# A change to a kernel

A Trainium2 kernel in raw Bass. Each change is traced through the code before it is run; then its result is given, and at the end why.

## The inputs

From the reference program:

~~~python
kernel_name = 'mk_recurrent_d4_jaxref_r8_4d6f2a'
~~~

The reference program's inputs, by name, type and shape:

~~~text
L0_attn_x: float32 [16, 256, 128]
L0_attn_Wq: float32 [128, 512]
L0_attn_Wk: float32 [128, 512]
L0_attn_Wv: float32 [128, 512]
L0_attn_betas: float32 [1, 8, 1, 64]
L0_attn_Wo: float32 [512, 128]
L0_ffn_W_fc: float32 [512, 128]
L0_ffn_ln_w: float32 [512]
L0_ffn_ln_b: float32 [512]
L0_ffn_W_proj: float32 [128, 512]
L1_attn_W_qkv: float32 [128, 384]
L1_attn_b_qkv: float32 [384]
L1_attn_W_proj: float32 [128, 128]
L1_attn_b_proj: float32 [128]
L1_ffn_router_kernel_DE: float32 [128, 8]
L1_ffn_kernel_gating_EDF: float32 [8, 128, 256]
L1_ffn_kernel_up_EDF: float32 [8, 128, 256]
L1_ffn_kernel_down_EFD: float32 [8, 256, 128]
L2_attn_Wq: float32 [128, 128]
L2_attn_bq: float32 [128]
L2_attn_Wk: float32 [128, 128]
L2_attn_bk: float32 [128]
L2_attn_Wv: float32 [128, 128]
L2_attn_bv: float32 [128]
L2_attn_Wo: float32 [128, 128]
L2_attn_bo: float32 [128]
L2_attn_beta: float32 [1]
L2_ffn_wg: float32 [128, 8]
L2_ffn_w1: float32 [8, 128, 512]
L2_ffn_b1: float32 [8, 512]
L2_ffn_w2: float32 [8, 512, 128]
L2_ffn_b2: float32 [8, 128]
L3_attn_in_proj_w: float32 [512, 128]
L3_attn_conv_w: float32 [256, 4]
L3_attn_conv_b: float32 [256]
L3_attn_x_proj_w: float32 [96, 256]
L3_attn_dt_proj_w: float32 [256, 64]
L3_attn_dt_proj_b: float32 [256]
L3_attn_A_log: float32 [256, 16]
L3_attn_D: float32 [256]
L3_attn_out_proj_w: float32 [128, 256]
L3_ffn_Wq: float32 [128, 128]
L3_ffn_bq: float32 [128]
L3_ffn_Wk: float32 [128, 128]
L3_ffn_bk: float32 [128]
L3_ffn_Wv: float32 [128, 128]
L3_ffn_bv: float32 [128]
L3_ffn_Wo: float32 [128, 128]
L3_ffn_bo: float32 [128]
L3_ffn_Wg: float32 [128, 8]
L3_ffn_bg: float32 [8]
L3_ffn_W1: float32 [8, 128, 512]
L3_ffn_b1: float32 [8, 512]
L3_ffn_W2: float32 [8, 512, 128]
L3_ffn_b2: float32 [8, 128]
L3_ffn_g1: float32 [128]
L3_ffn_be1: float32 [128]
L3_ffn_g2: float32 [128]
L3_ffn_be2: float32 [128]
~~~

## The kernel

This version passes the check below. Parts that the changes do not touch are left out, as marked.

~~~python
from contextlib import ExitStack
import concourse.bass as bass
from concourse import mybir
ALU = mybir.AluOpType
ACT = mybir.ActivationFunctionType
AX = mybir.AxisListType.X
F32 = mybir.dt.float32
P = 128
NSEQ, T, D = 16, 256, 128
TILES = T // P
LN_EPS = 1e-5
LAYERS = 4
# ... lines 13 to 19 left out
ROWS = 32
GR = ROWS // HD1
def later(n):
    return not isinstance(n, int) or n > 0
# ... lines 24 to 27 left out
def layer_norm_buffers(nc, ctx, c):
    c.stats = ctx.enter_context(nc.sbuf_tensor("ln_stats", [P, TILES, 6], F32))
    c.meanvar = ctx.enter_context(nc.sbuf_tensor("ln_meanvar", [P, TILES, 2], F32))
# ... lines 31 to 33 left out
    c.xn = ctx.enter_context(nc.sbuf_tensor("xn", [P, TILES, D], F32))
# ... lines 35 to 38 left out
    before = nc.snapshot_sems()
# ... lines 40 to 42 left out
class NormSems:
    def __init__(self, sem, name):
        self.var_ready = sem(name + "_var_ready")
        self.rstd_ready = sem(name + "_rstd_ready")
# ... lines 47 to 56 left out
def norm_power(nc, c, s, m):
    nc.gpsimd.wait_ge(s.var_ready, m + 1)
    nc.gpsimd.tensor_tensor(c.rstd[:, :], c.var_eps[:, :], c.minus_half[:, 0:TILES], ALU.pow).then_inc(s.rstd_ready, 1)
def norm_apply(nc, c, s, m, first):
    nc.vector.wait_ge(s.rstd_ready, m + 1)
# ... lines 62 to 64 left out
        done = nc.vector.tensor_scalar(c.xn[:, a, :], c.x[:, 2 * m + a, :], c.meanvar[:, a, 0:1],
                                       c.rstd[:, a:a + 1], ALU.subtract, ALU.mult)
# ... lines 67 to 70 left out
        done = nc.tensor.transpose(bank[:, a * P:(a + 1) * P], c.xn[:, a, :], c.ident[:, :])
# ... lines 72 to 87 left out
SG = 4
# ... lines 89 to 111 left out
def route_exp(nc, r, n):
    nc.scalar.wait_ge(r.shifted, n + 1)
    nc.scalar.activation(r.logits[:, :, :], r.logits[:, :, :], ACT.Exp).then_inc(r.exped, 1)
# ... lines 115 to 138 left out
def setup(nc, ctx, ctx01, A, c):
    def sb_all(name, shape):
        return ctx.enter_context(nc.sbuf_tensor(name, shape, F32))
    def sb(name, shape):
        return ctx01.enter_context(nc.sbuf_tensor(name, shape, F32))
# ... lines 144 to 154 left out
    c.same_head = sb_all("same_head", [P, 3, P])
# ... lines 156 to 190 left out
    with ExitStack() as tmp:
        wfc = tmp.enter_context(nc.sbuf_tensor("wfc", [P, F0 // P, D], F32))
        wproj = tmp.enter_context(nc.sbuf_tensor("wproj", [P, F0], F32))
        ones = tmp.enter_context(nc.sbuf_tensor("ones", [P, P], F32))
# ... lines 195 to 200 left out
        def _(sp):
# ... lines 202 to 235 left out
            sp.dma_start(c.x2_sorted.rearrange("(t p) d -> p t d", p=P),
                         c.x[:, TILES * NSEQ:TILES * NSEQ + 1, :].to_broadcast([P, TILES * NSEQ + RT2, D])).then_inc(c.x2_zeroed, 16)
            sp.dma_start(c.y2_sorted[TRASH2:, :].rearrange("(a p) d -> p a d", p=P),
                         c.x[:, TILES * NSEQ:TILES * NSEQ + 1, :].to_broadcast([P, RT2, D])).then_inc(c.w2_loaded, 16)
# ... lines 240 to 292 left out
        def _(pe):
            pe.wait_ge(consts_made, 1)
            pe.wait_ge(abs_sums, 1)
            nc.tensor.matmul(bank[2][:, 0:2], ones[:, :], sums[:, :], start=True, stop=True).then_inc(totals, 1)
# ... lines 297 to 301 left out
def layer0(nc, c):
    with ExitStack() as ctx:
        def sb(name, shape):
            return ctx.enter_context(nc.sbuf_tensor("a0_" + name, shape, F32))
        def sem(name):
            return layer_semaphore(nc, "l0_" + name)
        bank = [ctx.enter_context(nc.psum_tensor(f"l0_bank{i}", [P, 512], F32)) for i in range(8)]
        hid_bank, dot_bank, mem_bank, proj_bank = bank[0:2], bank[2:4], bank[4:6], bank[6:8]
        qk = sb("qk", [P, NCH0, 2, T])
# ... lines 311 to 323 left out
        rden = sb("rden", [P, 2, TILES, HALF0])
# ... lines 325 to 327 left out
        attT = sb("attT", [P, TILES, NCH0, P])
# ... lines 329 to 340 left out
        v_in_psum = sem("v_in_psum")
        v_taken = sem("v_taken")
# ... lines 343 to 370 left out
        def _(pe):
            def turn_x(m):
                if later(m):
                    pe.wait_ge(mem_taken, 2 * m)
                norm_transpose(nc, c, s, m, proj_bank[0])
            def project_qk(m, j):
                if j == 0:
                    pe.wait_ge(xnT_copied, m + 1)
                else:
                    pe.wait_ge(qk_copied, NCH0 * m + j - 1 if j >= 2 else NCH0 * m) if later(m) or j >= 2 else None
                cols = slice(j * P, (j + 1) * P)
                b = proj_bank[(j + 1) % 2]
                nc.tensor.matmul(b[:, 0:T], c.wq0[:, cols], c.xnT[:, :], start=True, stop=True)
                nc.tensor.matmul(b[:, T:2 * T], c.wk0[:, cols], c.xnT[:, :],
                                 start=True, stop=True).then_inc(qk_in_psum, 1)
            def project_v(m, a):
                pe.wait_ge(qk_copied, NCH0 * m + 3 + a)
                nc.tensor.matmul(proj_bank[(a + 1) % 2][:, :], c.xnT[:, a * P:(a + 1) * P], c.wv0[:, :],
                                 start=True, stop=True).then_inc(v_in_psum, 1)
            pe.sem_inc(mem_taken, 1)
            pe.sem_inc(dot_taken, 1)
            pe.sem_inc(sz_taken, TILES)
            turn_x(0)
            for j in range(NCH0):
                project_qk(0, j)
            for a in range(TILES):
                project_v(0, a)
            with pe.Fori(0, NSEQ) as n:
                def own_scores():
                    for odd in range(2):
                        rows = slice(DK0 * odd, DK0 * odd + DK0)
                        for ag in range(AG):
                            a, pair = divmod(ag, H0 // 2)
                            for g in range(P // SEG):
                                t0 = a * P + g * SEG
                                done = nc.tensor.matmul(
                                    dot_bank[odd][g * SEG:(g + 1) * SEG, ag * SEG:(ag + 1) * SEG],
                                    qk[rows, pair, 0, t0:t0 + SEG], qk[rows, pair, 1, t0:t0 + SEG],
# ... lines 409 to 427 left out
                def memory_out(hd):
                    if hd == 0:
                        pe.wait_ge(v_taken, TILES * n + TILES)
# ... lines 431 to 471 left out
                def project_out(a):
# ... lines 473 to 476 left out
                    for j in range(NCH0):
                        done = nc.tensor.matmul(mem_bank[a][:, D:2 * D], attT[:, a, j, :], c.wo0[:, j, :],
# ... lines 479 to 503 left out
                for j in range(NCH0):
                    project_qk(n + 1, j)
                for a in range(TILES):
                    turn_attention(a)
                for a in range(TILES):
                    project_v(n + 1, a)
                    project_out(a)
        @block.scalar
        def _(act):
            def copy_qk(m, j):
                if later(m) and j == 0:
                    act.wait_ge(scores_in_psum, 2 * m)
                act.wait_ge(qk_in_psum, NCH0 * m + j + 1)
                nc.scalar.activation(qk[:, j, :, :].rearrange("p a t -> p (a t)"), proj_bank[(j + 1) % 2][:, :],
                                     ACT.Copy).then_inc(qk_copied, 1)
            def exp_low(m, j):
                act.wait_ge(low_ready, NCH0 * m + j + 1)
                nc.scalar.activation(low[:, j % 2, :], low[:, j % 2, :], ACT.Exp).then_inc(low_exp, 1)
# ... lines 522 to 527 left out
            with act.Fori(0, NSEQ) as n:
                def copy_hT(a):
                    act.wait_ge(hT_in_psum, TILES * n + a + 1)
                    for j in range(KF):
                        done = nc.scalar.activation(hT[:, a, j, :], mem_bank[a][:, j * P:(j + 1) * P], ACT.Identity,
                                                    bias=c.lnb0[:, j:j + 1], scale=c.lnw0[:, j:j + 1])
                    done.then_inc(hT_copied, 1)
                def copy_attT(a):
                    act.wait_ge(attT_in_psum, TILES * n + a + 1)
                    nc.scalar.activation(attT[:, a, :, :].rearrange("p c t -> p (c t)"), mem_bank[a][:, :],
                                         ACT.Copy).then_inc(attT_copied, 1)
                def half_tanh(a):
                    act.wait_ge(sz_in_psum, TILES * n + a + 1)
                    nc.scalar.activation(th[:, a, :], mem_bank[a][:, 0:D], ACT.Tanh, scale=0.5).then_inc(th_ready, 1)
                for a in range(TILES):
                    act.wait_ge(shifted_ready, TILES * n + a + 1)
                    rows = shifted[:, a, :, :].rearrange("p h k -> p (h k)")
                    nc.scalar.activation(rows, rows, ACT.Exp, scale=DK0 ** -0.5).then_inc(exp_ready, 1)
# ... lines 546 to 571 left out
        def _(dve):
# ... lines 573 to 577 left out
            def take_low(m, j):
                dve.wait_ge(qk_copied, NCH0 * m + j + 1)
                v.tensor_scalar(low[:, j % 2, :], qk[:, j, :, :].rearrange("p a t -> p (a t)"), 0.0, None,
                                ALU.min).then_inc(low_ready, 1)
            def elu_plus_1(m, j):
                dve.wait_ge(low_exp, NCH0 * m + j + 1)
                v.scalar_tensor_tensor(
                    out=pos[:, j, :, :].rearrange("p a t -> p (a t)"),
                    in0=qk[:, j, :, :].rearrange("p a t -> p (a t)"), scalar=0.0,
# ... lines 587 to 599 left out
            with dve.Fori(0, NSEQ) as n:
                def take_v(a):
                    dve.wait_ge(v_in_psum, TILES * n + a + 1)
                    b = proj_bank[(a + 1) % 2]
                    v.tensor_tensor(vdot[:, a, :], b[:, :], c.gate1m[:, :], ALU.mult)
                    v.tensor_tensor(vmem[:, a, :, 0:DK0], b[:, :].rearrange("p (h v) -> p h v", h=H0),
                                    c.gate[:, :].rearrange("p (h v) -> p h v", h=H0), ALU.mult).then_inc(v_taken, 1)
# ... lines 607 to 616 left out
                def share_memory(half):
                    dve.wait_ge(mem_used, H0 * n + (half + 1) * HALF0)
                    banks = proj_bank if half == 0 else hid_bank
                    mem = [b[:, 0:HALF0 * W0].rearrange("p (h v) -> p h v", v=W0) for b in banks]
                    for a in range(TILES):
                        v.reciprocal(rden[:, half, a, :], mem[a][:, :, DK0])
                    v.drain()
                    for a in range(TILES):
                        done = v.tensor_tensor(part[:, half, a, :, :], mem[a][:, :, 0:DK0],
                                               bcast(rden[:, half, a, :], DK0), ALU.mult)
                    done.then_inc(mem_taken, 1)
                def combine(half):
                    lo, heads = half * HALF0 * DK0, slice(half * HALF0, (half + 1) * HALF0)
                    col = (1 - half) * HALF0 * DK0
# ... lines 631 to 634 left out
                    if half == 1:
                        done.then_inc(dot_taken, 1)
                    v.drain()
                    for a in range(TILES):
                        done = v.tensor_tensor(att[:, a, lo:lo + HALF0 * DK0].rearrange("p (h v) -> p h v", v=DK0),
                                               part[:, half, a, :, :], part2[:, a, :, :], ALU.add)
                    if half == 1:
# ... lines 642 to 668 left out
                v.reciprocal(recip[:, :, :].rearrange("p a h -> p (a h)"),
# ... lines 670 to 701 left out
def layer1(nc, c):
    with ExitStack() as ctx:
        def sb(name, shape, dtype=F32):
            return ctx.enter_context(nc.sbuf_tensor("b1_" + name, shape, dtype))
        def sem(name):
            return layer_semaphore(nc, "l1_" + name)
# ... lines 708 to 763 left out
        s_in_psum = sem("s_in_psum")
# ... lines 765 to 772 left out
        def _(pe):
# ... lines 774 to 783 left out
            def route(m):
                pe.wait_ge(read[2], PERB * m + 1)
                for a in range(TILES):
                    done = nc.tensor.matmul(bank[2][:, a * E1:(a + 1) * E1], c.xnT[:, a * P:(a + 1) * P],
                                            c.router1[:, :], start=True, stop=True)
                done.then_inc(logits_in_psum, 1)
            for i in range(8):
                pe.sem_inc(read[i], 1)
# ... lines 792 to 795 left out
            route(0)
            with pe.Fori(0, NSEQ) as n:
# ... lines 798 to 863 left out
                route(n + 1)
# ... lines 865 to 872 left out
                done.then_inc(s_in_psum, 1)
        @block.scalar
        def _(act):
            act.wait_ge(zeroed, 1)
            norm_copy(nc, c, s, 0, bank[5], read[5])
            with act.Fori(0, NSEQ) as n:
                def tanh_gate(k):
                    act.wait_ge(hidden_in_psum, CH * n + k + 1)
                    nc.scalar.activation(th[:, k % 2, :], bank[5 + k % 2][:, 0:T], ACT.Tanh, scale=0.5)\
                        .then_inc(th_ready, 1)
                def exp_scores(h):
                    act.wait_ge(read[1 + h % 2], PERB * n + h // 2 + 3)
                    for a, cols in enumerate((slice(0, P), slice(P, 3 * P))):
                        done = nc.scalar.activation(neg[:, h % RP, cols], neg[:, h % RP, cols], ACT.Exp,
                                                    bias=nmax[:, h % RP, a:a + 1], scale=-1.0,
# ... lines 888 to 903 left out
                for i in range(GR):
                    nc.scalar.activation(qT[:, i, :], bank[0][:, 0:T], ACT.Copy, scale=c.row_mask[:, i:i + 1])\
# ... lines 906 to 908 left out
                for k in range(H1 + 2):
# ... lines 910 to 913 left out
                    if k == 0:
                        act.wait_ge(diff_ready, n + 1)
                        nc.scalar.activation(ediff[:, :], diff[:, :], ACT.Exp).then_inc(ediff_ready, 1)
# ... lines 917 to 921 left out
                nc.scalar.activation(th_z[:, :, :], acc[:, :, :], ACT.Tanh, scale=0.5).then_inc(th_z_ready, 1)
# ... lines 923 to 930 left out
        def _(dve):
# ... lines 932 to 962 left out
            with dve.Fori(0, NSEQ) as n:
# ... lines 964 to 1000 left out
                for k in range(H1):
# ... lines 1002 to 1008 left out
                    if k == 0:
# ... lines 1010 to 1012 left out
                        nc.vector.reciprocal(first[:, :], ediff1[:, :])
# ... lines 1014 to 1036 left out
                nc.vector.reciprocal(recip[:, :, :], total[:, :, :])
# ... lines 1038 to 1046 left out
                dve.wait_ge(s_in_psum, n + 1)
                nc.vector.tensor_tensor(s_out[:, :, :], bank[0][:, 0:TILES * D].rearrange("p (a d) -> p a d", d=D),
                                        c.bproj1[:, :].unsqueeze(1).to_broadcast([P, TILES, D]), ALU.add)\
# ... lines 1050 to 1057 left out
def l2_memory(nc, ctx, c):
# ... lines 1059 to 1062 left out
    c.gate_all2 = ctx.enter_context(nc.sbuf_tensor("l2_gate_all", [P, NTK], F32))
    c.slot_all2 = ctx.enter_context(nc.sbuf_tensor("l2_slot_all", [P, NTK], mybir.dt.uint32))
def l2_attention(nc, c):
    with ExitStack() as ctx:
        def sb(name, shape, dtype=F32):
            return ctx.enter_context(nc.sbuf_tensor("c2_" + name, shape, dtype))
        def sem(name):
            return layer_semaphore(nc, "l2_" + name)
        RB, RT = RB2, RT2
        ROUND = 2 * RB
        assert NSEQ == 2 * ROUND
        turn_bank, lg_bank, cnt_bank, qk_bank, v_bank, att_bank, den_bank, s_bank = (
            ctx.enter_context(nc.psum_tensor(f"l2_{k}_bank", [P, 512], F32))
            for k in ("turn", "lg", "cnt", "qk", "v", "att", "den", "s"))
        ones = sb("ones", [P, T])
        wT = sb("wT", [P, 4, P])
        proj = sb("proj", [P, 4, P])
        brow = sb("brow", [P, 4, P])
        bcol = sb("bcol", [P, 4])
        nbeta = sb("nbeta", [P, 1])
        xn = sb("xn", [P, ROUND, TILES, D])
        xnT = sb("xnT", [P, 2, T])
        qk = sb("qk", [P, 2, 2, T])
# ... lines 1086 to 1091 stand in the diff
        most, total, top, recip, place, gate = (sb(k, [P, RT]) for k in ("most", "total", "top", "recip", "place", "gate"))
        order = sb("order", [P, RT, E2])
        mask = sb("mask", [P, RT + 1, E2])
        rank_e = sb("rank_e", [P, RT, E2])
        rank, fits, where = (sb(k, [P, RT]) for k in ("rank", "fits", "where"))
        slot = sb("slot", [P, 2, RT], mybir.dt.uint32)
        seen = sb("seen", [P, E2])
        from_end = sb("from_end", [P, E2])
        trash = sb("trash", [P, RT])
        var_ready = sem("var_ready")
        rstd_ready = sem("rstd_ready")
        xn_ready = sem("xn_ready")
        xnT_in_psum = sem("xnT_in_psum")
        xnT_ready = sem("xnT_ready")
# ... lines 1106 to 1110 left out
        logits_in_psum = sem("logits_in_psum")
        logits_taken = sem("logits_taken")
        logits_exped = sem("logits_exped")
        mask_ready = sem("mask_ready")
        count_in_psum = sem("count_in_psum")
        count_taken = sem("count_taken")
        qk_in_psum = sem("qk_in_psum")
        qk_exped = sem("qk_exped")
        qk_ready = sem("qk_ready")
        v_in_psum = sem("v_in_psum")
# ... lines 1121 to 1126 stand in the diff
        s_taken = sem("s_taken")
        slots_ready = sem("slots_ready")
        scattered = sem("scattered")
        xn_free = sem("xn_free")
        trash_loaded = sem("trash_loaded")
        act_step = sem("act_step")
        pool_step = sem("pool_step")
        block = ctx.enter_context(nc.Block())
        @block.sync
        def _(sp):
# ... lines 1137 to 1142 left out
        def _(pe):
# ... lines 1144 to 1148 left out
            for i in range(4):
                done = nc.tensor.transpose(v_bank[:, i * P:(i + 1) * P], brow[:, i, :], c.ident[:, :])
            done.then_inc(biases_turned, 1)
            def turn(m, q):
                pe.wait_ge(xn_ready, m + 1)
                if later(m):
                    pe.wait_ge(xnT_ready, m)
                for a in range(TILES):
                    done = nc.tensor.transpose(turn_bank[:, a * P:(a + 1) * P], xn[:, q, a, :], c.ident[:, :])
                done.then_inc(xnT_in_psum, 1)
            def route(m, q, batch):
                pe.wait_ge(xnT_ready, m + 1)
                if q % RB == 0 and later(m):
                    pe.wait_ge(logits_taken, batch)
                for a in range(TILES):
                    t = TILES * (q % RB) + a
# ... lines 1165 to 1177 stand in the diff
                    done = nc.tensor.matmul(v_bank[:, i * T:(i + 1) * T], proj[:, 2 + i, :], xnT[:, q % 2, :],
                                            start=True, stop=True)
# ... lines 1180 to 1202 stand in the diff
                                         mask[:, :, :].rearrange("p t e -> p (t e)"), start=True, stop=False)
                        for t in range(RT):
                            done = nc.tensor.matmul(cnt_bank[:, (t + 1) * E2:(RT + 1) * E2], ones[:, 0:P],
# ... lines 1206 to 1217 stand in the diff
            nc.scalar.activation(c.beta[:, :], c.beta[:, :], ACT.Exp).then_inc(beta_exp, 1)
            def copy_xnT(m, q):
                act.wait_ge(xnT_in_psum, m + 1)
# ... lines 1221 to 1234 stand in the diff
                act.wait_ge(s_in_psum, m + 1)
                act.sem_inc(act_step, 1)
                nc.scalar.activation(c.s_all2[:, bass.ds(TILES * m, TILES), :],
                                     s_bank[:, 0:TILES * D].rearrange("p (a d) -> p a d", d=D), ACT.Copy)\
                    .then_inc(s_taken, 1)
            load_exp_ln(nc)
            copy_xnT(0, 0)
# ... lines 1242 to 1255 stand in the diff
            def power(m):
# ... lines 1257 to 1276 stand in the diff
        def _(dve):
            v = nc.vector
            dve.wait_ge(trash_loaded, 16)
            v.memset(seen[:, :], 0.0)
            v.memset(ones[:, :], 1.0)
            v.memset(mask[:, RT, :], 0.0)
            v.tensor_scalar(from_end[:, :], c.iota8[:, :], -float(E2), None, ALU.add)
            dve.sem_inc(count_taken, 1)
            dve.sem_inc(xn_free, 1)
            dve.sem_inc(qcum_ready, 1)
            dve.wait_ge(weights_turned, 1)
            v.tensor_copy(wT[:, :, :], qk_bank[:, :].rearrange("p (i d) -> p i d", i=4))
            v.drain()
            for dst, src in ((proj, [wT[:, i, :] for i in range(3)]),
# ... lines 1291 to 1304 left out
            for i in range(4):
                col = v_bank[:, i * P:i * P + 1]
                if i < 2:
                    v.tensor_scalar(bcol[:, i:i + 1], col, nbeta[:, 0:1], None, ALU.mult)
                else:
                    v.tensor_copy(bcol[:, i:i + 1], col)
            v.drain().then_inc(attention_ready, 2)
            def stats_one(m):
                for a in range(TILES):
                    v.bn_stats(c.stats[:, a, :], c.x[:, TILES * m + a, :])
            def stats_two():
                for a in range(TILES):
                    v.bn_aggr(c.meanvar[:, a, :], c.stats[:, a, :])
            def stats_three():
                v.tensor_scalar(c.var_eps[:, :], c.meanvar[:, :, 1], LN_EPS, None, ALU.add).then_inc(var_ready, 1)
            def stats(m):
                stats_one(m)
                v.drain()
                stats_two()
# ... lines 1324 to 1330 stand in the diff
                done.then_inc(xn_ready, 1)
            def shift_logits(n):
                rows = lg_bank[:, 0:RT * E2].rearrange("p (t e) -> p t e", e=E2)
                dve.wait_ge(logits_in_psum, n + 1)
                v.tensor_reduce(most[:, :], rows, AX, ALU.max)
                v.drain()
                v.tensor_tensor(logits[:, :, :], rows, bcast(most[:, :], E2), ALU.subtract).then_inc(logits_taken, 1)
            def find_best(batch):
                dve.wait_ge(logits_exped, batch + 1)
# ... lines 1340 to 1343 left out
                v.reciprocal(recip[:, :], total[:, :])
                v.drain()
                v.scalar_tensor_tensor(out=order[:, :, :], in0=order[:, :, :], scalar=-float(E2),
                                       in1=c.iota8[:, :].unsqueeze(1).to_broadcast([P, RT, E2]),
# ... lines 1348 to 1352 left out
                v.tensor_tensor(mask[:, 0:RT, :], from_end[:, :].unsqueeze(1).to_broadcast([P, RT, E2]),
                                bcast(place[:, :], E2), ALU.is_equal).then_inc(mask_ready, 1)
            def find_slots(batch, half):
                dve.wait_ge(count_in_psum, batch + 1)
                v.tensor_tensor(rank_e[:, :, :], cnt_bank[:, 0:RT * E2].rearrange("p (t e) -> p t e", e=E2),
                                seen[:, :].unsqueeze(1).to_broadcast([P, RT, E2]), ALU.add)
                v.drain()
                v.tensor_tensor(rank_e[:, :, :], rank_e[:, :, :], mask[:, 0:RT, :], ALU.mult)
                v.tensor_tensor(seen[:, :], seen[:, :], cnt_bank[:, RT * E2:(RT + 1) * E2], ALU.add)\
                    .then_inc(count_taken, 1)
                v.drain()
                v.tensor_reduce(rank[:, :], rank_e[:, :, :], AX, ALU.add)
                v.drain()
                v.tensor_scalar(fits[:, :], rank[:, :], float(CAP2), None, ALU.is_le)
                v.scalar_tensor_tensor(out=where[:, :], in0=place[:, :], scalar=float(CAP2), in1=rank[:, :],
                                       op0=ALU.mult, op1=ALU.add)
                v.drain()
                v.scalar_tensor_tensor(out=where[:, :], in0=where[:, :], scalar=float(E2 * CAP2 - 1),
                                       in1=trash[:, :], op0=ALU.add, op1=ALU.subtract)
                v.tensor_tensor(c.gate_all2[:, bass.ds(RT * batch, RT)], gate[:, :], fits[:, :], ALU.mult)
                v.drain()
                v.tensor_tensor(where[:, :], where[:, :], fits[:, :], ALU.mult)
                v.drain()
                v.tensor_tensor(where[:, :], where[:, :], trash[:, :], ALU.add)
# ... lines 1377 to 1420 stand in the diff
            return ctx.enter_context(nc.sbuf_tensor("c2e_" + name, shape, dtype))
        def sem(name):
            return layer_semaphore(nc, "l2e_" + name)
        NT = NSEQ * T // TPB
        KF = F2 // P
        XB = 4
        turn_bank = [ctx.enter_context(nc.psum_tensor(f"c2e_turn{i}", [P, 512], F32)) for i in range(2)]
        hid_bank = [ctx.enter_context(nc.psum_tensor(f"c2e_hid{i}", [P, KF, T], F32)) for i in range(2)]
        y_bank = [ctx.enter_context(nc.psum_tensor(f"c2e_y{i}", [P, 512], F32)) for i in range(2)]
# ... lines 1430 to 1443 left out
        def _(sp):
            def rows(dram, t):
                return dram[TPB * t:TPB * (t + 1), :].rearrange("(a p) d -> p a d", p=P)
            for t in range(NT):
                if t >= XB:
                    sp.wait_ge(xgT_in_psum, t - XB + 1)
                sp.dma_start(xg[:, t % XB, :, :], rows(c.x2_sorted, t)).then_inc(xg_loaded[t % XB], 16)
# ... lines 1451 to 1460 left out
        def _(pe):
            def turn(t):
                pe.wait_ge(xg_loaded[t % XB], 16 * (t // XB + 1))
                if t >= 2:
                    pe.wait_ge(xgT_ready, t - 1)
                for a in range(TILES):
                    done = nc.tensor.transpose(turn_bank[t % 2][:, a * P:(a + 1) * P], xg[:, t % XB, a, :], c.ident[:, :])
                done.then_inc(xgT_in_psum, 1)
# ... lines 1469 to 1488 left out
            turn(0)
            turn(1)
            up(0)
            for t in range(NT):
                if t + 2 < NT:
                    turn(t + 2)
# ... lines 1495 to 1510 left out
        def _(dve):
# ... lines 1512 to 1519 left out
            for t in range(NT):
# ... lines 1521 to 1526 left out
                nc.vector.tensor_tensor(yo[:, t % 2, :, :], y_bank[t % 2][:, 0:TILES * D].rearrange("p (a d) -> p a d", d=D),
                                        c.b22[:, e, :].unsqueeze(1).to_broadcast([P, TILES, D]), ALU.add)\
                    .then_inc(yo_ready, 1)
def l2_combine(nc, c):
    with ExitStack() as ctx:
        G = 4
        NGR = TILES * NSEQ // G
        YB = 4
        def sb(name, shape, dtype=F32):
            return ctx.enter_context(nc.sbuf_tensor("c2c_" + name, shape, dtype))
        def sem(name):
            return layer_semaphore(nc, "l2c_" + name)
# ... lines 1539 to 1546 left out
        def _(pool):
            for g in range(NGR):
                if g >= YB:
                    pool.wait_ge(z_ready, g - YB + 1)
                for i in range(G):
                    nc.gpsimd.indirect_dma_start(yg[:, g % YB, i, :], None, c.y2_sorted,
                                                 bass.IndirectOffsetOnAxis(ap=c.slot_all2[:, G * g + i:G * g + i + 1], axis=0))\
                        .then_inc(yg_loaded[g % YB], 16)
        @block.scalar
        def _(act):
            for g in range(NGR):
# ... lines 1558 to 1560 left out
                for i in range(G):
                    t = G * g + i
                    done = nc.scalar.activation(z[:, g % 2, i, :], yg[:, g % YB, i, :], ACT.Silu,
                                                scale=c.gate_all2[:, t:t + 1])
                done.then_inc(z_ready, 1)
        @block.vector
        def _(dve):
            v = nc.vector
            for g in range(NGR):
                tiles = slice(G * g, G * (g + 1))
                v.tensor_tensor(c.s_all2[:, tiles, :], c.s_all2[:, tiles, :],
                                c.w2["bo"][:, :].unsqueeze(1).to_broadcast([P, G, D]), ALU.add)
                dve.wait_ge(z_ready, g + 1)
                v.drain()
                v.tensor_tensor(z[:, g % 2, :, :], z[:, g % 2, :, :], c.s_all2[:, tiles, :], ALU.mult)
                v.drain()
                v.tensor_tensor(c.x[:, tiles, :], c.x[:, tiles, :], z[:, g % 2, :, :], ALU.add).then_inc(closed, 1)
def layer3_weights(nc, ctx, A, c):
    def sb(name, shape):
        return ctx.enter_context(nc.sbuf_tensor("w3_" + name, shape, F32))
# ... lines 1581 to 1610 left out
def layer3(nc, c):
    w = c.w3
    with ExitStack() as ctx:
        def sb(name, shape, dtype=F32):
            return ctx.enter_context(nc.sbuf_tensor("d3_" + name, shape, dtype))
        def sem(name):
            return layer_semaphore(nc, "l3_" + name)
# ... lines 1618 to 1633 left out
        xn = sb("xn2", [P, 2, TILES, D])
# ... lines 1635 to 1660 left out
        qk = sb("qk", [P, TILES, 2, H3, ROWS])
# ... lines 1662 to 1668 left out
        resid = c.xn
        x1 = sb("x1", [P, TILES, D])
        x1T = yT
        rows = acc = c.same_head[:, 0:TILES, :]
        s_out, th_z, u = yT[:, :].rearrange("p (a d) -> p a d", d=D), x1, y
        stats = sb("stats", [P, TILES, 6])
# ... lines 1675 to 1691 left out
        xnT_ready = sem("xnT_ready")
# ... lines 1693 to 1714 left out
        rstd_ready = sem("rstd_ready")
# ... lines 1716 to 1750 left out
        s_in_psum = sem("s_in_psum")
        s_taken = sem("s_taken")
# ... lines 1753 to 1756 left out
        def _(pe):
            wqkv = w.qkv[:, :, :].rearrange("p i d -> p (i d)")
            def turn_x(m, par):
                pe.wait_ge(s.xn_ready, m + 1)
                for a in range(TILES):
                    done = nc.tensor.transpose(bank[:, 5, a * P:(a + 1) * P], xn[:, par, a, :], c.ident[:, :])
# ... lines 1763 to 1789 left out
            def turn_heads(i, banks):
                for j in range(NBLK):
                    for a in range(TILES):
                        cols = slice(j % 2 * T + a * P, j % 2 * T + (a + 1) * P)
                        done = nc.tensor.transpose(banks[:, j // 2, cols],
                                                   qk[:, a, i, GR * j:GR * (j + 1), :].rearrange("p h w -> p (h w)"),
# ... lines 1796 to 1827 left out
            def out_rows(m):
# ... lines 1829 to 1833 left out
                done.then_inc(s_in_psum, 1)
# ... lines 1835 to 1859 left out
            pe.wait_ge(xnT_ready, 1)
# ... lines 1861 to 1866 left out
            with pe.Fori(0, NSEQ // 4) as m:
                for q in range(4):
                    n, par = 4 * m + q, q % 2
                    def heads_out(blk):
                        pe.wait_ge(probs_ready, HP * n + 2 * blk + 2)
                        if blk == 2:
                            pe.wait_ge(s_taken, n + 1)
# ... lines 1874 to 1915 left out
                    pe.wait_ge(xnT_ready, n + 2)
# ... lines 1917 to 1962 left out
        def _(act):
            v = nc.scalar
            def copy_xnT(m):
                act.wait_ge(s.xnT_in_psum, m + 1)
                v.activation(xnT, bank[:, 5, 0:T], ACT.Copy).then_inc(xnT_ready, 1)
# ... lines 1968 to 1984 left out
            def copy_xdbl(m):
                act.wait_ge(xdbl_in_psum, m + 1)
                if later(m):
                    act.wait_ge(bc_stored, 16 * m)
                v.activation(xdbl[:, :], bank[0:XD, 2, 0:T], ACT.Copy).then_inc(xdbl_ready, 1)
            def log_part(m, j):
# ... lines 1991 to 1993 left out
                v.activation(dneg[:, :, :], dneg[:, :, :], ACT.Exp)
                v.drain()
                v.activation(dneg[:, :, :], dneg[:, :, :], ACT.Ln, bias=1.0).then_inc(dlog_ready, 1)
            def decays(m, g, i):
# ... lines 1998 to 2001 left out
                for k in range(SG):
                    done = v.activation(dA[i][:, g % (NG - 1), k, 1:T], delta[:, i, 1:T], ACT.Exp,
                                        scale=negA[:, i, SG * g + k:SG * g + k + 1])
                done.then_inc(dA_ready, 1)
            def exp_scores(n, p):
# ... lines 2007 to 2009 left out
                v.activation(probs[:, p % PS, :, :], back[:, 2 * (p % 2):2 * (p % 2) + 2, :], ACT.Exp,
                             scale=float(HD3) ** -0.5).then_inc(probs_ready, 1)
# ... lines 2012 to 2016 left out
            v.activation(negA[:, :, :], w.A_log[:, :, :], ACT.Exp).then_inc(a_exp, 1)
            copy_xnT(0)
# ... lines 2019 to 2027 left out
            with act.Fori(0, NSEQ // 4) as m:
                for q in range(4):
# ... lines 2030 to 2039 left out
                    for p in range(2, HP):
                        exp_scores(n, p)
                        if p == 6:
                            copy_xnT(n + 1)
# ... lines 2044 to 2068 left out
                    v.activation(th_z[:, :, :], rows[:, :, :], ACT.Tanh, scale=0.5).then_inc(th_z_ready, 1)
                    for p in range(2):
                        exp_scores(n + 1, p)
                    act.wait_ge(s_in_psum, n + 1)
                    v.activation(s_out[:, :, :], bank[:, 7, 0:TILES * D].rearrange("p (a d) -> p a d", d=D), ACT.Copy)\
                        .then_inc(s_taken, 1)
        @block.gpsimd
        def _(pool):
            wide_bo = w.bo[:, :].unsqueeze(1).to_broadcast([P, TILES, D])
            def residual(m, par):
                pool.wait_ge(s.xn_ready, m + 1)
                pool.wait_ge(rows_ready, m + 1)
                nc.gpsimd.tensor_tensor(resid[:, :, :], xn[:, par, :, :], wide_bo, ALU.add).then_inc(resid_ready, 1)
            def inner_power(count):
                pool.wait_ge(var_ready, count)
                nc.gpsimd.tensor_tensor(rstd[:, :], var_eps[:, :], c.minus_half[:, 0:TILES], ALU.pow)\
                    .then_inc(rstd_ready, 1)
# ... lines 2086 to 2088 left out
            with pool.Fori(0, NSEQ // 4) as m:
                for q in range(4):
                    n, par = 4 * m + q, q % 2
                    def add_group(g):
                        pool.wait_ge(cstate_ready, NG * n + g + 1)
                        pool.sem_inc(pool_step, 1)
                        if g > 1:
                            pool.wait_ge(group_added, 16 * CI * ((NG - 1) * n + g - 1))
                            pool.sem_inc(pool_step, 1)
# ... lines 2098 to 2107 left out
                    pool.sem_inc(pool_step, 1)
# ... lines 2109 to 2139 left out
        def _(dve):
# ... lines 2141 to 2145 left out
            v.memset(qk[:, :, :, :, :], 0.0)
            v.drain()
            v.memset(vaug[:, :, :, HD3:HD3 + 1], 1.0)
            v.memset(qk[:, :, 1, :, HD3:QK], 1.0)
            dve.sem_inc(rows_ready, 1)
            dve.sem_inc(acc_taken, 2)
            dve.sem_inc(b2_taken, 1)
            dve.sem_inc(s_taken, 1)
            dve.sem_inc(down_in_psum, 2)
# ... lines 2155 to 2161 left out
            def norm_rows(m, par):
                dve.wait_ge(s.rstd_ready, m + 1)
                for a in range(TILES):
                    done = v.tensor_scalar(xn[:, par, a, :], c.x[:, 2 * m + a, :], c.meanvar[:, a, 0:1],
# ... lines 2166 to 2233 left out
            def inner_apply(out, weight, bias, count):
                dve.wait_ge(rstd_ready, count)
# ... lines 2236 to 2268 left out
            with dve.Fori(0, NSEQ // 4) as m:
                for q in range(4):
                    n, par = 4 * m + q, q % 2
                    def scan(g, i):
                        dve.wait_ge(dA_ready, CI * NG * n + CI * g + i + 1)
                        group = st[i][:, SG * g:SG * (g + 1), :].rearrange("p m t -> p (m t)")
                        done = v.tensor_tensor_scan(group, dA[i][:, g % (NG - 1), :, :].rearrange("p m t -> p (m t)"),
                                                    group, 0.0, ALU.mult, ALU.add)
                        if g == 0:
                            done.then_inc(scanned, 1)
# ... lines 2279 to 2382 left out
                    dve.wait_ge(s_taken, n + 2)
# ... lines 2384 to 2399 left out
def program(nc, A, out):
    with ExitStack() as ctx:
        c = Core()
        c.A = A
        c.x2_sorted, c.y2_sorted = (nc.dram_tensor(k, (TRASH2 + RT2 * P, D), F32, kind="Internal").ap()
# ... lines 2405 to 2455 left out
~~~

## The check

Each version is built for the chip and then run in the instruction-level simulator with its race detector on. The run must end, and the outputs must be finite and agree with the reference within bounds. A version can fail by a data race, a semaphore race, a deadlock, NaN or inf, wrong values, a read of memory that it has not written, or a refusal by the build. The simulator fills memory that was never written with NaN and refuses most reads of bytes that still belong to an earlier tile. The race detector takes semaphore waits and drains, with what follows from them, as order. Queue order serves between TensorE's matmuls and transposes, except in the row-tile case below; on another engine it does not order a compute instruction's write after an earlier compute instruction's read, whatever the distance. It also counts as data races, when nothing orders them, two engines on one PSUM bank and 32-partition quadrant, reads included; two matmuls from different row tiles of one tiling mode into one bank and quadrant; and two Pool instructions in which different Q7 cores both read or both write the same 16 partitions, the cores being counted from each operand's start partition. A wait on an engine's compute instruction covers its earlier compute instructions. Most reads of SBUF or PSUM bytes last written under another tensor's name are refused, padding included.

## Change 1, to the kernel above

~~~diff
--- before.py
+++ after.py
@@ -1086,6 +1086,7 @@
         kvk = sb("kvk", [P, 2, T])
         cum = sb("cum", [P, 3, T])
         qcum = sb("qcum", [P, 3, T])
+        lden = sb("lden", [P, T])
         rden = sb("rden", [P, T])
         attT = sb("attT", [P, T])
         logits = sb("logits", [P, RT, E2])
@@ -1121,6 +1122,7 @@
         v_taken = sem("v_taken")
         qcum_ready = sem("qcum_ready")
         den_in_psum = sem("den_in_psum")
+        rden_ready = sem("rden_ready")
         att_in_psum = sem("att_in_psum")
         attT_ready = sem("attT_ready")
         s_in_psum = sem("s_in_psum")
@@ -1165,13 +1167,15 @@
                     done = nc.tensor.matmul(lg_bank[:, t * E2:(t + 1) * E2], xnT[:, q % 2, a * P:(a + 1) * P],
                                             c.wg2[:, :], start=True, stop=True)
                 done.then_inc(logits_in_psum, 1)
-            def project(m, q):
+            def project_qk(m, q):
+                pe.wait_ge(xnT_ready, m + 1)
                 if later(m):
                     pe.wait_ge(qk_exped, m)
                 for i in range(2):
                     done = nc.tensor.matmul(qk_bank[:, i * T:(i + 1) * T], proj[:, i, :], xnT[:, q % 2, :],
                                             start=True, stop=True)
                 done.then_inc(qk_in_psum, 1)
+            def project_v(m, q):
                 if later(m):
                     pe.wait_ge(v_taken, m)
                 for i in range(2):
@@ -1180,23 +1184,37 @@
                 done.then_inc(v_in_psum, 1)
             turn(0, 0)
             pe.wait_ge(attention_ready, 1)
-            pe.wait_ge(xnT_ready, 1)
-            project(0, 0)
+            project_qk(0, 0)
             route(0, 0, 0)
+            project_v(0, 0)
+            turn(1, 1)
+            project_qk(1, 1)
+            route(1, 1, 0)
+            project_v(1, 1)
+            def attend(m):
+                pe.wait_ge(qcum_ready, m + 2)
+                nc.tensor.matmul(den_bank[:, 0:T], c.same_head[:, 2, :], qcum[:, 2, :],
+                                 start=True, stop=True).then_inc(den_in_psum, 1)
+                nc.tensor.matmul(att_bank[:, 0:T], c.same_head[:, 0, :], qcum[:, 0, :], start=True, stop=False)
+                nc.tensor.matmul(att_bank[:, 0:T], c.same_head[:, 1, :], qcum[:, 1, :], start=False, stop=True)\
+                    .then_inc(att_in_psum, 1)
+            attend(0)
             with pe.Fori(0, NSEQ // ROUND) as m:
                 for q in range(ROUND):
                     n, batch = ROUND * m + q, 2 * m + q // RB
-                    turn(n + 1, (q + 1) % ROUND)
-                    pe.wait_ge(xnT_ready, n + 2)
-                    project(n + 1, (q + 1) % ROUND)
-                    route(n + 1, (q + 1) % ROUND, 2 * m + (q + 1) // RB)
-                    pe.wait_ge(qcum_ready, n + 2)
-                    nc.tensor.matmul(den_bank[:, 0:T], c.same_head[:, 2, :], qcum[:, 2, :],
-                                     start=True, stop=True).then_inc(den_in_psum, 1)
-                    nc.tensor.matmul(att_bank[:, 0:T], c.same_head[:, 0, :], qcum[:, 0, :], start=True, stop=False)
-                    nc.tensor.matmul(att_bank[:, 0:T], c.same_head[:, 1, :], qcum[:, 1, :], start=False, stop=True)\
-                        .then_inc(att_in_psum, 1)
-                    if q % RB == RB - 1:
+                    ahead = (q + 2) % ROUND
+                    turn(n + 2, ahead)
+                    project_qk(n + 2, ahead)
+                    route(n + 2, ahead, 2 * m + (q + 2) // RB)
+                    project_v(n + 2, ahead)
+                    pe.wait_ge(attT_ready, n + 1)
+                    pe.wait_ge(s_taken, n + 1)
+                    for a in range(TILES):
+                        done = nc.tensor.matmul(s_bank[:, a * D:(a + 1) * D], attT[:, a * P:(a + 1) * P],
+                                                wT[:, 3, :], start=True, stop=True)
+                    done.then_inc(s_in_psum, 1)
+                    attend(n + 1)
+                    if q % RB == RB - 2:
                         pe.wait_ge(mask_ready, batch + 1)
                         pe.wait_ge(count_taken, batch + 1)
                         nc.tensor.matmul(cnt_bank[:, 0:(RT + 1) * E2], c.until[:, :],
@@ -1206,12 +1224,6 @@
                                                     mask[:, t, :].unsqueeze(1).to_broadcast([P, RT - t, E2]),
                                                     start=False, stop=(t == RT - 1))
                         done.then_inc(count_in_psum, 1)
-                    pe.wait_ge(attT_ready, n + 1)
-                    pe.wait_ge(s_taken, n + 1)
-                    for a in range(TILES):
-                        done = nc.tensor.matmul(s_bank[:, a * D:(a + 1) * D], attT[:, a * P:(a + 1) * P],
-                                                wT[:, 3, :], start=True, stop=True)
-                    done.then_inc(s_in_psum, 1)
         @block.scalar
         def _(act):
             act.wait_ge(c.w2_loaded, c.W2_ALL)
@@ -1221,14 +1233,16 @@
                 nc.scalar.activation(xnT[:, q % 2, :], turn_bank[:, 0:T], ACT.Copy).then_inc(xnT_ready, 1)
             def exp_qk(m, q):
                 act.wait_ge(qk_in_psum, m + 1)
-                if later(m):
+                if later(m - 1):
                     act.wait_ge(qcum_ready, m)
                 for i in range(2):
                     done = nc.scalar.activation(qk[:, q % 2, i, :], qk_bank[:, i * T:(i + 1) * T], ACT.Exp,
                                                 bias=bcol[:, i:i + 1], scale=nbeta[:, 0:1])
                 done.then_inc(qk_exped, 1)
+            def log_qk(q):
                 act.drain()
                 nc.scalar.activation(qk[:, q % 2, :, :], qk[:, q % 2, :, :], ACT.Ln, bias=1.0)
+            def share_qk(q):
                 act.drain()
                 nc.scalar.activation(qk[:, q % 2, :, :], qk[:, q % 2, :, :], ACT.Exp, scale=-1.0).then_inc(qk_ready, 1)
             def take_s(m):
@@ -1242,14 +1256,26 @@
             act.wait_ge(attention_ready, 1)
             act.sem_inc(s_taken, 1)
             exp_qk(0, 0)
+            log_qk(0)
+            share_qk(0)
+            copy_xnT(1, 1)
+            exp_qk(1, 1)
+            log_qk(1)
+            share_qk(1)
             with act.Fori(0, NSEQ // ROUND) as m:
                 for q in range(ROUND):
                     n, batch = ROUND * m + q, 2 * m + q // RB
-                    if q % RB == RB - 1:
+                    act.wait_ge(den_in_psum, n + 1)
+                    nc.scalar.activation(lden[:, :], den_bank[:, 0:T], ACT.Ln)
+                    if q % RB == RB - 2:
                         act.wait_ge(logits_taken, batch + 1)
                         nc.scalar.activation(logits[:, :, :], logits[:, :, :], ACT.Exp).then_inc(logits_exped, 1)
-                    copy_xnT(n + 1, q + 1)
-                    exp_qk(n + 1, q + 1)
+                    act.drain()
+                    nc.scalar.activation(rden[:, :], lden[:, :], ACT.Exp, scale=-1.0).then_inc(rden_ready, 1)
+                    copy_xnT(n + 2, q)
+                    exp_qk(n + 2, q)
+                    log_qk(q)
+                    share_qk(q)
                     take_s(n)
         @block.gpsimd
         def _(pool):
@@ -1257,20 +1283,28 @@
                 pool.wait_ge(var_ready, m + 1)
                 nc.gpsimd.tensor_tensor(c.rstd[:, :], c.var_eps[:, :], c.minus_half[:, 0:TILES], ALU.pow)\
                     .then_inc(rstd_ready, 1)
-            power(0)
-            power(1)
+            for i in range(3):
+                power(i)
             pool.wait_ge(c.x2_zeroed, 16)
             with pool.Fori(0, NSEQ // ROUND) as m:
                 for q in range(ROUND):
                     n, batch = ROUND * m + q, 2 * m + q // RB
-                    power(n + 2)
+                    def scatter(tiles):
+                        for t in tiles:
+                            nc.gpsimd.indirect_dma_start(
+                                c.x2_sorted, bass.IndirectOffsetOnAxis(ap=slot[:, q // RB, t:t + 1], axis=0),
+                                xn[:, RB * (q // RB) + t // TILES, t % TILES, :], None).then_inc(scattered, 16)
+                    if q == ROUND - 2:
+                        pool.wait_ge(scattered, 16 * RT * batch)
+                        pool.sem_inc(xn_free, 1)
                     if q % RB == RB - 1:
                         pool.wait_ge(slots_ready, batch + 1)
                         pool.sem_inc(pool_step, 1)
-                        for t in range(RT):
-                            nc.gpsimd.indirect_dma_start(
-                                c.x2_sorted, bass.IndirectOffsetOnAxis(ap=slot[:, q // RB, t:t + 1], axis=0),
-                                xn[:, RB * (q // RB) + t // TILES, t % TILES, :], None).then_inc(scattered, 16)
+                        scatter(range(2))
+                    power(n + 3)
+                    if q % RB == RB - 1:
+                        scatter(range(2, RT))
+                    if q == ROUND - 1:
                         pool.wait_ge(scattered, 16 * RT * (batch + 1))
                         pool.sem_inc(xn_free, 1)
         @block.vector
@@ -1324,7 +1358,8 @@
                 v.drain()
                 stats_three()
             def apply(m, q):
-                dve.wait_ge(rstd_ready, m + 1)
+                if isinstance(m, int) and m < 2:
+                    dve.wait_ge(rstd_ready, m + 1)
                 for a in range(TILES):
                     done = v.tensor_scalar(xn[:, q, a, :], c.x[:, TILES * m + a, :], c.meanvar[:, a, 0:1],
                                            c.rstd[:, a:a + 1], ALU.subtract, ALU.mult)
@@ -1377,44 +1412,60 @@
                 v.drain()
                 v.tensor_copy(slot[:, half, :], where[:, :]).then_inc(slots_ready, 1)
                 v.tensor_copy(c.slot_all2[:, bass.ds(RT * batch, RT)], where[:, :])
+            def take_kv(m, q):
+                dve.wait_ge(qk_ready, m + 1)
+                dve.wait_ge(v_in_psum, m + 1)
+                for i in range(2):
+                    done = v.scalar_tensor_tensor(out=kvk[:, i, :], in0=v_bank[:, i * T:(i + 1) * T],
+                                                  scalar=bcol[:, 2 + i:3 + i], in1=qk[:, q % 2, 1, :],
+                                                  op0=ALU.add, op1=ALU.mult)
+                done.then_inc(v_taken, 1)
+            def scan(m, q, i):
+                v.tensor_tensor_scan(cum[:, i, :], ones[:, :], kvk[:, i, :] if i < 2 else qk[:, q % 2, 1, :], 0.0,
+                                     ALU.mult, ALU.add)
+            def times_q(q):
+                v.tensor_tensor(qcum[:, :, :], cum[:, :, :], qk[:, q % 2, 0, :].unsqueeze(1).to_broadcast([P, 3, T]),
+                                ALU.mult).then_inc(qcum_ready, 1)
             stats(0)
             apply(0, 0)
             v.drain()
             stats(1)
+            apply(1, 1)
+            v.drain()
+            stats(2)
+            take_kv(0, 0)
+            v.drain()
+            for i in range(3):
+                scan(0, 0, i)
+            v.drain()
+            times_q(0)
             with dve.Fori(0, NSEQ // ROUND) as m:
                 for q in range(ROUND):
                     n, batch, half = ROUND * m + q, 2 * m + q // RB, q // RB
-                    closing = q % RB == RB - 1
+                    two, three = (n + k if q + k <= ROUND else ROUND + (q + k) % ROUND for k in (2, 3))
+                    closing = q % RB == RB - 2
                     if closing:
-                        shift_logits(n)
+                        shift_logits(n + 1)
                         dve.wait_ge(xn_free, batch + 1)
-                    apply(n + 1, (q + 1) % ROUND)
-                    dve.wait_ge(qk_ready, n + 1)
-                    dve.wait_ge(v_in_psum, n + 1)
-                    for i in range(2):
-                        done = v.scalar_tensor_tensor(out=kvk[:, i, :], in0=v_bank[:, i * T:(i + 1) * T],
-                                                      scalar=bcol[:, 2 + i:3 + i], in1=qk[:, q % 2, 1, :],
-                                                      op0=ALU.add, op1=ALU.mult)
-                    done.then_inc(v_taken, 1)
-                    stats_one(n + 2 if q < ROUND - 1 else ROUND + 1)
+                    stats_one(three)
+                    dve.wait_ge(rstd_ready, n + 3)
+                    apply(two, (q + 2) % ROUND)
                     v.drain()
+                    stats_two()
+                    take_kv(n + 1, q + 1)
+                    v.drain()
+                    stats_three()
+                    if q % RB == RB - 1:
+                        find_slots(batch, half)
                     for i in range(3):
-                        v.tensor_tensor_scan(cum[:, i, :], ones[:, :], kvk[:, i, :] if i < 2 else qk[:, q % 2, 1, :], 0.0,
-                                             ALU.mult, ALU.add)
-                    stats_two()
+                        scan(n + 1, q + 1, i)
+                    dve.wait_ge(rden_ready, n + 1)
+                    dve.wait_ge(att_in_psum, n + 1)
+                    v.tensor_tensor(attT[:, :], att_bank[:, 0:T], rden[:, :], ALU.mult).then_inc(attT_ready, 1)
                     v.drain()
-                    v.tensor_tensor(qcum[:, :, :], cum[:, :, :], qk[:, q % 2, 0, :].unsqueeze(1).to_broadcast([P, 3, T]),
-                                    ALU.mult).then_inc(qcum_ready, 1)
-                    stats_three()
+                    times_q(q + 1)
                     if closing:
                         find_best(batch)
-                    dve.wait_ge(den_in_psum, n + 1)
-                    v.reciprocal(rden[:, :], den_bank[:, 0:T])
-                    v.drain()
-                    dve.wait_ge(att_in_psum, n + 1)
-                    v.tensor_tensor(attT[:, :], att_bank[:, 0:T], rden[:, :], ALU.mult).then_inc(attT_ready, 1)
-                    if closing:
-                        find_slots(batch, half)
 def l2_experts(nc, c):
     with ExitStack() as ctx:
         def sb(name, shape, dtype=F32):
~~~

### Trace

1. Hunks in order.
 - 1086: new `lden` [P,T], 1 KiB per partition. 1121: new semaphore `rden_ready`.
 - 1165: `project` becomes `project_qk` (now with an `xnT_ready` wait) and `project_v`; `qk_bank`, `v_bank`.
 - 1180: PE prologue gains sequence 1 and `attend(0)`; the loop works on n+2, then the s matmuls of n, then `attend(n + 1)`; counts move to q%RB == RB-2.
 - 1206: old s matmuls removed.
 - 1221: `exp_qk` waits only if `later(m - 1)`; split into `log_qk` and `share_qk`.
 - 1242: Scalar computes `rden` as Exp(-Ln(den)) and works on n+2.
 - Pool runs power(n+3), splits the scatter, moves the q=3 `xn_free` increment to q=6.
 - 1324: `apply` waits by itself only for integer m < 2.
 - 1377: DVE loop reordered: apply n+2, stats n+3, kv and scan n+1, attT n.

2. Constants. `ROUND = 2 * RB` and `NSEQ == 2 * ROUND` with NSEQ 16 give ROUND 8, RB 4. A batch has four sequences of TILES = 2, so RT = 8. Fori makes two trips.

3. Can `xnT` be overwritten early? `copy_xnT(n + 2, q)` writes slot q%2, last read by the projections and route of n. It waits `xnT_in_psum` ≥ n+3. The transposes of n+2 follow `project_v` of n+1 on PE, and the wait covers earlier PE work. `ahead` and q have equal parity. `turn` waits `xnT_ready` ≥ n+2, the copy that empties `turn_bank`. Closed.

4. Is the relaxed `exp_qk` wait enough? `qcum_ready` is seeded with 1; `times_q` of sequence k makes it k+2. `exp_qk(m)` waits ≥ m, hence times_q(m-2), the last reader of the same `qk` slot, after its scan and kv reads. For m=1 slot 1 is fresh, so no wait is needed. For m=2: ≥2, times_q(0). Middle, m=9: ≥9, times_q(7). Both in-place steps have `act.drain()` in front. DVE in trip n reads slot (q+1)%2 while Scalar writes q%2. Closed.

5. PSUM handovers. `project_qk(n + 2)` waits `qk_exped` ≥ n+2, exp of n+1 finished. `project_v(n + 2)` waits `v_taken` ≥ n+2, take_kv(n+1). The weight and bias use of these two banks is ended by `attention_ready`. In `lg_bank`, at q=2 the route has index 4 and waits `logits_taken` ≥ 2m+1; at q=6 index 0 waits ≥ 2m+2. These are the batches that `shift_logits(n + 1)` takes at q=2 and 6, and its wait n+2 is exactly the count after route(n+1). No bank conflict there.

6. Denominator path. Scalar waits `den_in_psum` ≥ n+1, reads `den_bank` into `lden`, drains, writes `rden`. Who protects `den_bank` against `attend(n + 1)`? PE first waits `attT_ready` ≥ n+1; that DVE multiply waits `rden_ready` ≥ n+1, which follows the Ln. `rden` is rewritten only after `attend(n)`, itself after `attT_ready` ≥ n. `lden` read by the old Exp and rewritten by the next Ln has the drains of `log_qk` and `share_qk` between. Its first read follows its first write. The Trainium skill's ScalarE page says one table set holds exp and ln, and `load_exp_ln(nc)` precedes; it also puts exp error at hundreds of ULP at worst, around 1e-5 relative. The sigmoid factors are positive, so den is positive if `same_head[:, 2]` is non-negative; its fill is left out.

7. `attT`, `qcum`, `cum`. `attT` of n is written after `att_in_psum` ≥ n+1; attend(n) follows the s matmuls of n-1 on PE, so they have read the old one. The same wait covers all three reads of `qcum` before `times_q(q + 1)` rewrites it. `cum` written by scans is read after a drain; its next write comes after the next trip's drains. `kvk` likewise. `s_taken`, seeded 1, reaches n+1 with take_s(n-1).

8. Norm statistics. DVE trip n: `stats_one(three)`, wait `rstd_ready` ≥ n+3, apply n+2, drain, `stats_two`, drain, `stats_three`. power(n+3) overwrites `c.rstd` after `var_ready` ≥ n+4, issued behind the apply that read it. `var_eps` is rewritten after power(n+2) has signalled. `meanvar` is rewritten after a drain. Prologue: apply(0,0) and apply(1,1) use their own waits, stats(2) gives var_ready 3, Pool's third power answers, and trip 0 waits for 3. Closed.

9. Indices. q=5: three = n+3, which is 16 at n=13. q=6: two = n+2 = 16 at n=14, three = ROUND+1 = 9. q=7: two = 9, three = 10. In round 0 these are the true 9 and 10; in round 1 they are discarded look-ahead. Maximum index 16 equals the old `stats_one(n + 2)` at q=6. The stats of one trip match the apply of the next.

10. Is `xn` overwritten during scatters? Seed `xn_free` = 1. Pool at q=6 waits `scattered` ≥ 128·(2m+1), then increments; at q=7 waits 128·(2m+2), then increments. m=0: 2, 3; m=1: 4, 5. DVE needs 1 at q=2, 2 at q=6 before slot 0 (batch 0 landed), 3 at m=1 q=2 before slot 4 (batch 1 landed), 4 at q=6. Each `scattered` threshold is the full total issued so far, so no partial count can meet it, as the DMA page demands. `trash` rows repeated across batches are also separated: batch 2m+1 is issued at q=7, after q=6's wait. `slot` halves are reused later than these waits.

11. Second scatter part: behind power(n+3), its offsets and rows were already covered by `slots_ready`. Pool stays one instruction stream, so tiles 2 to 7 inherit that wait.

12. Counting. find_best at q=2 raises `mask_ready`; PE at the end of its q=2 trip waits for it and for `count_taken` ≥ batch+1; find_slots at q=3 waits `count_in_psum` ≥ batch+1. The next mask write is at q=6. `place` and `gate` pass through drains of the q=3 trip. Scalar's in-place exp waits `logits_taken`, find_best waits `logits_exped`. Closed.

13. Deadlock? In trip n PE needs take_kv(n+1); that needs share_qk(n+1) and project_v(n+1), both from trip n-1. DVE's `rden_ready` needs attend(n), of trip n-1. Scalar's exp_qk(n+2) needs project_qk(n+2), before any PE wait on this trip's kv. PE's mask wait needs the end of DVE trip n, whose needs are all met earlier. Pool at q=3 waits find_slots while DVE needs only power(n+2), already done; at q=6 it frees `xn` before power. No cycle.

14. Tail, n=15: xn_ready 18, qk_exped ≥17, v_taken ≥17 (1+16), qcum_ready ≥18 (1+1+16), logits_taken ≥4 for route 16 at n=14: all reached.

15. Space grows by 1 KiB and one semaphore; the totals cannot be formed from the printed lines. The new operands are legal: Scalar reads PSUM, writes SBUF fp32.

16. Nothing found fails. The riskiest new access is the `xn` write at q=6 with batch 0 scatters possibly in flight; `pool.wait_ge(scattered, 16 * RT * batch)` before `pool.sem_inc(xn_free, 1)` closes it. Remaining doubt lies in the unseen space total and in the Ln-based reciprocal. The forecast is a pass.

Verdict before the run: it passes the check (chance of passing: 87 in 100).

### Result

The version passed the check. It also gave the right result on a Trainium2 chip.

## Why change 1 passed

A near version failed with a data race:

~~~text
RaceCondition: Single-core race (core 0)
READ(ln_meanvar) without proper synchronization with prior op WRITE(ln_meanvar) which is DVE instruction #3990, but this READ is only synchronized with DVE instructions through #3989.
Prior Instruction I-2767 : DVE BNStatsAggregate out=[dt.float32@ln_meanvar_set:[[4, 128], [1, 2]]] in=[dt.float32@ln_stats_set:[[12, 128], [1, 6]]] 
[cut]
~~~

From that version to this one:

~~~diff
--- before.py
+++ after.py
@@ -1295,4 +1295,7 @@
                                 c.x2_sorted, bass.IndirectOffsetOnAxis(ap=slot[:, q // RB, t:t + 1], axis=0),
                                 xn[:, RB * (q // RB) + t // TILES, t % TILES, :], None).then_inc(scattered, 16)
+                    if q == ROUND - 2:
+                        pool.wait_ge(scattered, 16 * RT * batch)
+                        pool.sem_inc(xn_free, 1)
                     if q % RB == RB - 1:
                         pool.wait_ge(slots_ready, batch + 1)
@@ -1302,7 +1305,4 @@
                     if q % RB == RB - 1:
                         scatter(range(2, RT))
-                    if q == ROUND - 2:
-                        pool.wait_ge(scattered, 16 * RT * batch)
-                        pool.sem_inc(xn_free, 1)
                     if q == ROUND - 1:
                         pool.wait_ge(scattered, 16 * RT * (batch + 1))
@@ -1448,17 +1448,16 @@
                         shift_logits(n + 1)
                         dve.wait_ge(xn_free, batch + 1)
+                    stats_one(three)
                     dve.wait_ge(rstd_ready, n + 3)
                     apply(two, (q + 2) % ROUND)
-                    stats_one(three)
+                    v.drain()
+                    stats_two()
                     take_kv(n + 1, q + 1)
                     v.drain()
-                    stats_two()
+                    stats_three()
                     if q % RB == RB - 1:
                         find_slots(batch, half)
-                        v.drain()
-                    scan(n + 1, q + 1, 0)
-                    scan(n + 1, q + 1, 1)
-                    stats_three()
-                    scan(n + 1, q + 1, 2)
+                    for i in range(3):
+                        scan(n + 1, q + 1, i)
                     dve.wait_ge(rden_ready, n + 1)
                     dve.wait_ge(att_in_psum, n + 1)
~~~

It holds most narrowly in the DVE loop. `stats_three` reads `c.meanvar[:, :, 1]`, which `bn_aggr` in `stats_two` wrote on the same queue. The passing order is `stats_two()`, `take_kv(n + 1, q + 1)`, `v.drain()`, `stats_three()`, so one drain lies between write and read on every q.

The near version called `stats_two()` after that drain. It then met a drain only inside `if q % RB == RB - 1:`, through `find_slots` and the drain after it. On the other six of eight q values only scans 0 and 1 lay between `bn_aggr` and the read in `stats_three`.

The message names `BNStatsAggregate` writing `ln_meanvar` as DVE instruction #3990, with the read ordered only through #3989. The reader is cut, so `stats_three` is the likely one.

The deciding rule is that a same-engine read after a write needs a semaphore or drain. The message shows the checker enforcing it, and the Trainium skill's VectorE page says the pipeline flush does not make such a read safe. The page also measured that one intervening DVE op removed the staleness, so the harm of this missing drain on a chip is not run and unclear.

The trace in hindsight. The forecast was right. Step 8 decided it: "drain, `stats_two`, drain, `stats_three`" is exactly the order the near version lacked. Step 13 also closes a real risk: Pool frees `xn` before `power(n+3)`, whose `var_ready` of n+4 comes from a DVE trip that first waits `xn_free` of 2m+2 at q=6. The recounted thresholds in steps 4, 5, 10 and 14 agree with the code. Step 6 left the `same_head` fill open and step 15 the space total; the pass and the right result on the chip settle both, along with the accuracy of the Exp and Ln reciprocal.

To carry over. When Vector work is reordered to hide drains, check that each write and its same-engine read still have a drain or wait between them on every loop index, not only where a conditional block happens to bring one.
